# A change to a kernel

A Trainium2 kernel in raw Bass. Each change is traced through the code before it is run; then its result is given, and at the end why.

## The kernel

This version passes the check below. Parts that the changes do not touch are left out, as marked.

~~~python
from contextlib import ExitStack
import numpy as np
import concourse.bass as bass
from concourse import mybir
F32 = mybir.dt.float32
BF16 = mybir.dt.bfloat16
F32R = mybir.dt.float32r
ACT = mybir.ActivationFunctionType
ALU = mybir.AluOpType
AX = mybir.AxisListType.X
P = 128
NSEQ, SEQ, DIM = 8, 512, 128
TOK = NSEQ * SEQ
# ... lines 14 to 16 left out
GROUPS = HEADS * PADH // P
HPG = P // PADH
# ... lines 19 to 23 left out
N_PROBS = 8
# ... lines 25 to 30 left out
DEPTH, HD, WIN = 6, 64, 32
INNER = HEADS * HD
PAIRS = HEADS // 2
HALF_HD = HD // 2
QHEADS = P // HALF_HD
QUADS = HEADS // QHEADS
TOKS = SEQ // 2
STEPS = 2 * QUADS
BLK = 2 * WIN
KEYS = BLK + WIN
NBLK = SEQ // BLK
NB = TOKS // BLK
QK_SCALE = 8.0
DIM_INNER = int(DIM * 4 * 2 / 3)
CHUNKS = [(c, min(P, DIM_INNER - c)) for c in range(0, DIM_INNER, P)]
NC = len(CHUNKS)
MASKED = 1e30
# ... lines 48 to 59 stand in the diff
        wk = sb("s1_wk", [P, GROUPS * P])
        wv = sb("s1_wv", [P, GROUPS * P])
        wo = sb("s1_wo", [P, GROUPS, DIM])
        bq = sb("s1_bq", [P, GROUPS])
        bk = sb("s1_bk", [P, GROUPS])
        bv = sb("s1_bv", [P, GROUPS * P])
        bo = sb("s1_bo", [P, 1])
        mean_w = sb("s1_mean_w", [P, P])
        eps = sb("s1_eps", [P, 1])
        ident = sb("s1_ident", [P, P])
        ident_b = sb("s1_ident_b", [P, P], BF16)
        causal = sb("s1_causal", [P, P])
        causal_b = sb("s1_causal_b", [P, P], BF16)
# ... lines 73 to 77 left out
        q_t = sb("s1_q", [P, SEQ])
        q_split = sb("s1_q_split", [P, SEQ], F32R)
        k_raw = sb("s1_k_raw", [P, SEQ])
        k_t = sb("s1_k", [P, 2, GROUPS, SEQ], F32R)
        q_diag = sb("s1_q_diag", [P, 2, HEADS, SEQ], F32R)
        v = sb("s1_v", [P, 2, QB, GROUPS * P])
        neg_max = sb("s1_neg_max", [P, UNITS])
        den = sb("s1_den", [P, UNITS])
        rden = sb("s1_rden", [P, UNITS])
        probs = sb("s1_probs", [P, N_PROBS, SEQ])
        probs_t = sb("s1_probs_t", [P, 2, HPG, QB, P])
        y_t = sb("s1_y", [P, GROUPS, SEQ])
# ... lines 90 to 96 stand in the diff
                 (bv[:, :], d["a_bv"].partition_broadcast(P)), (bo[:, :], d["a_bo"]),
                 (ident[:, :], d["c_ident"]), (causal[:, :], d["c_causal"]), (own_rows[:, :], d["c_own_rows"])]
        n_loaded = 16 * len(loads)
        block = st.enter_context(nc.Block())
        def seq_of(t, s):
            return t[:, bass.ds(s * SEQ, SEQ)]
        def sequences(eng, prepare, unit, finish):
            def units(s, par, first=False, last=False):
                for t in range(UNITS):
                    unit(s, par, t, first, last)
            prepare(0, 0, 0)
            units(0, 0, first=True)
            with eng.Fori(0, NSEQ // 2 - 1) as pair:
                units(pair * 2 + 1, 1)
                units(pair * 2 + 2, 0)
            units(NSEQ - 1, 1, last=True)
# ... lines 113 to 115 left out
        def event(s, par, t, kind, first):
# ... lines 117 to 119 left out
            if n or i < 0 or g >= GROUPS or i % 3 != kind:
                return None
            return (s, par, g) if early else (s + 1, 1 - par, g)
        def behind(s, par, t, lag, first):
            u = t - lag
            if u >= UNITS or (u < 0 and first):
                return None
            return (s, par, u) if u >= 0 else (s - 1, 1 - par, UNITS + u)
        def on_vector(u):
            return u % HPG == 0
        def pt(u):
            return S["pt_vector"] if on_vector(u) else S["pt_scalar"]
        def pt_count(s, u):
            if on_vector(u):
                return s * SETS + (u // HPG + 1)
            return s * (SETS * (HPG - 1)) + (u // HPG * (HPG - 1) + u % HPG)
        @block.sync
        def _(sp):
# ... lines 138 to 143 stand in the diff
            pool.memset(eps[:, :], EPS).then_inc(S["const_ready"], 1)
            def normalise(s, u):
                n = P * (UNIT_LIST[u][1] + 1)
                pool.wait_ge(S["rden_done"], s * UNITS + (u + 1))
                row = probs[:, u % N_PROBS, 0:n]
                nc.gpsimd.tensor_tensor(row, row, rden[:, u:u + 1].to_broadcast([P, n]), ALU.mult)\
                  .then_inc(S["probs_done"], 1)
            def diag(s, par, h):
                pool.wait_ge(S["q_split"], s * GROUPS + (h // HPG + 1))
                rows = own_rows[:, h % HPG:h % HPG + 1].to_broadcast([P, SEQ])
                nc.gpsimd.tensor_tensor(q_diag[:, par, h, :], q_split[:, :].bitcast(F32), rows, ALU.mult)\
                  .then_inc(S["diag_pool"], 1)
# ... lines 156 to 159 left out
            def unit(s, par, t, first, last):
                if t < UNITS:
                    normalise(s, t)
                if t < UNITS and not last:
# ... lines 164 to 168 left out
        def copy_out(eng_wait, copy, s, u, first):
            nb, of_set = UNIT_LIST[u][1] + 1, u // HPG
            eng_wait(S["tr_done"], s * UNITS + (u + 1))
            if not (first and of_set < 2):
                eng_wait(S["pv_done"], s * SETS + (of_set - 1))
# ... lines 174 to 176 left out
        def _(act):
# ... lines 178 to 186 left out
            def keys(s, par, g):
                wait(act, S["k_split"], s * GROUPS + g)
                act.wait_ge(S["proj_done"], s * PROJECTIONS + (3 * g + 2))
                for dst in (k_raw[:, :], k_t[:, par, g, :]):
                    last = nc.scalar.activation(dst, proj_bank[:, :], ACT.Identity, bias=bk[:, g:g + 1])
                last.then_inc(S["k_ready"], 1)
# ... lines 193 to 201 left out
            def unit(s, par, t, first, last):
# ... lines 203 to 208 left out
                if t < UNITS:
# ... lines 210 to 213 left out
                    nc.scalar.activation(probs[:, t % N_PROBS, 0:n], score_bank[t % 4][:, 0:n], ACT.Exp, scale=-1.0,
                                         bias=neg_max[:, t:t + 1], accum_out=den[:, t:t + 1]).then_inc(S["exp_done"], 1)
                of = behind(s, par, t, PV_LAG + 1, first)
                if of and (of[2] + 1) % (QB * HPG) == 0:
                    g = of[2] // (QB * HPG)
                    act.wait_ge(S["pv_done"], of[0] * SETS + (of[2] + 1) // HPG)
                    if g == 0 and not first:
                        act.wait_ge(S["wo_done"], of[0])
                    nc.scalar.activation(y_t[:, g, :], y_bank[:, :], ACT.Copy).then_inc(S["y_ready"], 1)
# ... lines 223 to 227 left out
                if t < UNITS and not last:
# ... lines 229 to 237 left out
        def _(dve):
# ... lines 239 to 245 left out
            def divide(k, dst):
                dve.wait_ge(S["ln_rstd"], k + 1)
                nc.vector.tensor_tensor(dst, xc[:, :], rstd[:, :], ALU.mult).then_inc(S["ln_xn"], 1)
            def queries(s, g):
# ... lines 250 to 253 left out
                for dst in (q_t[:, :], q_split[:, :]):
                    last = nc.vector.tensor_scalar(dst, proj_bank[:, :], bq[:, g:g + 1], -float(HD1) ** -0.5,
                                                   ALU.add, ALU.mult)
                last.then_inc(S["q_ready"], 1)
            def query_rest(s, g):
                dve.wait_ge(S["q_ready"], s * GROUPS + (g + 1))
                rows = slice(2 * PADH, 3 * PADH)
                nc.vector.tensor_tensor(q_split[rows, :], q_t[rows, :], q_split[rows, :].bitcast(F32), ALU.subtract)\
                  .then_inc(S["q_split"], 1)
            def key_rest(s, par, g):
                dve.wait_ge(S["k_ready"], s * GROUPS + (g + 1))
                rows = slice(PADH, 2 * PADH)
                nc.vector.tensor_tensor(k_t[rows, par, g, :], k_raw[rows, :], k_t[rows, par, g, :].bitcast(F32),
                                        ALU.subtract).then_inc(S["k_split"], 1)
            def values(s, par, b):
                dve.wait_ge(S["proj_done"], s * PROJECTIONS + (3 * b + 3))
                nc.vector.tensor_tensor(v[:, par, b, :], proj_bank[:, :], bv[:, :], ALU.add).then_inc(S["v_ready"], 1)
            def diag(s, par, h):
                dve.wait_ge(S["q_split"], s * GROUPS + (h // HPG + 1))
                nc.vector.tensor_scalar(q_diag[:, par, h, :], q_split[:, :].bitcast(F32),
                                        own_rows[:, h % HPG:h % HPG + 1], None, ALU.mult)\
                  .then_inc(S["diag_vector"], 1)
            def residual(s):
                dve.wait_ge(S["wo_done"], s + 1)
                nc.vector.scalar_tensor_tensor(seq_of(res_sb, s), proj_bank[:, :], bo[:, 0:1], seq_of(res_sb, s),
                                               ALU.add, ALU.add).then_inc(S["res_done"], 1)
            def prepare(s, par, k):
                centre(k, seq_of(res_sb, s))
# ... lines 282 to 288 left out
            def finish(s, k):
                residual(s)
                dve.wait_ge(S["res_done"], s + 1)
                centre(k, seq_of(res_sb, s))
                divide(k, seq_of(u_sb, s))
            def unit(s, par, t, first, last):
                if t < UNITS:
                    n = P * (UNIT_LIST[t][1] + 1)
                    dve.wait_ge(S["score_done"], s * UNITS + (t + 1))
                    nc.vector.tensor_reduce(neg_max[:, t:t + 1], score_bank[t % 4][:, 0:n], AX, ALU.min)\
# ... lines 299 to 307 left out
                if t < UNITS and not first:
                    if t == WO_AT:
                        residual(s - 1)
                    if t == RES_LN_AT:
                        dve.wait_ge(S["res_done"], s)
                        centre(2 * s, seq_of(res_sb, s - 1))
                    if t == RES_LN_AT + 5:
                        divide(2 * s, seq_of(u_sb, s - 1))
                if t < UNITS and not last:
                    if t == X_LN_AT:
                        dve.wait_ge(S["others_loaded"], 16)
                        centre(2 * s + 1, seq_of(res_sb, s + 1))
# ... lines 320 to 339 left out
        def _(pe):
# ... lines 341 to 363 left out
            def output(s):
                pe.wait_ge(S["y_ready"], s * GROUPS + GROUPS)
                for g in range(GROUPS):
                    last = nc.tensor.matmul(proj_bank[:, :], wo[:, g, :], y_t[:, g, :],
                                            start=(g == 0), stop=(g == GROUPS - 1))
                last.then_inc(S["wo_done"], 1)
            def prepare(s, par, k):
                mean(seq_of(res_sb, s))
# ... lines 372 to 375 left out
            def finish(s, k):
                output(s)
                pe.wait_ge(S["res_done"], s + 1)
                mean(seq_of(res_sb, s))
                var(k)
                pe.wait_ge(S["ln_xn"], k + 1)
            def unit(s, par, t, first, last):
                if t < UNITS:
# ... lines 384 to 391 left out
                    nc.tensor.matmul(score_bank[t % 4][:, 0:n], q_diag[:, par, g * HPG + i, b * P:(b + 1) * P],
                                     k_t[:, par, g, 0:n], start=True, stop=False, skip_group_check=True)
                    nc.tensor.matmul(score_bank[t % 4][:, n - P:n], ident_b[:, :], causal_b[:, :],
                                     start=False, stop=True, skip_group_check=True).then_inc(S["score_done"], 1)
# ... lines 396 to 408 left out
                if of and (of[2] + 1) % HPG == 0:
# ... lines 410 to 416 left out
                    if b == 0 and not (first and g == 0):
                        pe.wait_ge(S["y_ready"], us * GROUPS + g)
                    for kb in range(b + 1):
                        for i in range(HPG):
                            done = nc.tensor.matmul(
# ... lines 422 to 424 left out
                                start=(kb == 0), stop=(kb == b), tile_position=(0, PADH * i))
                    done.then_inc(S["pv_done"], 1)
                if t < UNITS and not first:
                    if t == WO_AT:
                        output(s - 1)
                    if t == RES_LN_AT:
                        pe.wait_ge(S["res_done"], s)
                        mean(seq_of(res_sb, s - 1))
                    if t == RES_LN_AT + 3:
                        var(2 * s)
                if t < UNITS and not last:
                    if t == X_LN_AT:
# ... lines 437 to 441 left out
                        mean(seq_of(res_sb, s + 1))
# ... lines 443 to 446 left out
                        queries(of[0], 2 * s + 1, of[2])
                    of = event(s, par, t, KEYS_OF, first)
                    if of:
                        keys(of[0], of[2])
                    of = event(s, par, t, VALUES, first)
                    if of:
                        values(of[0], of[2])
            sequences(pe, prepare, unit, finish)
V_UNITS = [(half, j) for half in range(2) for j in range(NBLK)]
V_PER_STEP = len(V_UNITS) // STEPS
LAG_MIX, LAG_NORM, LAG_SCORE, LAG_VALUE = 1, 2, 3, 4
WO_STEP = LAG_VALUE
# ... lines 459 to 465 stand in the diff
        def sem(name):
            return st.enter_context(nc.semaphore(name))
        proj_ps = st.enter_context(nc.psum_tensor("s2_proj", [P, 2, 2, TOKS], F32))
        bank = [st.enter_context(nc.psum_tensor(f"s2_bank{i}", [P, 512], F32)) for i in range(2, 8)]
        ss_bank, score_bank, v_bank, y_bank = bank[0], bank[1:3], bank[3:5], bank[5]
        up_bank = [tuple(proj_ps[:, i, :, :].rearrange("p a t -> p (a t)") for i in range(2)),
                   (v_bank[0][:, :], v_bank[1][:, :]), (score_bank[0][:, :], score_bank[1][:, :])]
        w_high = sb("s2_w_high", [P, QUADS * 4 * P + INNER], F32R)
        w_rest = sb("s2_w_rest", [P, QUADS * 4 * P + INNER], F32R)
        wqk = [w[:, 0:QUADS * 4 * P].rearrange("p (a b n) -> p a b n", a=QUADS, b=4) for w in (w_high, w_rest)]
        wv = [w[:, QUADS * 4 * P:] for w in (w_high, w_rest)]
        wo = sb("s2_wo", [P, PAIRS, DIM])
# ... lines 478 to 484 left out
        ident = sb("s2_ident", [P, P])
        ident_b = sb("s2_ident_b", [P, P], BF16)
        band_b = sb("s2_band_b", [P, 2, NB * KEYS], BF16)
        same_head = sb("s2_same_head", [P, P])
        mean_w = sb("s2_mean_w", [P, P])
        eps = sb("s2_eps", [P, 1])
        ln_shift = sb("s2_ln_shift", [P, 1])
        xs_raw = sb("s2_xs_raw", [P, WIN + SEQ])
        xs_high = sb("s2_xs_high", [P, WIN + SEQ], F32R)
        xs_rest = sb("s2_xs_rest", [P, WIN + SEQ], F32R)
        v = sb("s2_v", [P, 2, NBLK, INNER // 2])
        sq = sb("s2_sq", [P, 2, 2, TOKS])
# ... lines 497 to 502 stand in the diff
        rden = sb("s2_rden", [P, 2, 2, NB])
        probs = sb("s2_probs", [P, 2, 2, NB, KEYS])
        probs_t = sb("s2_probs_t", [P, 2, NB, 2, BLK])
        y_t = sb("s2_y", [P, PAIRS, SEQ])
        w_raw = y_t[:, :, :].rearrange("p a t -> p (a t)")[:, 0:QUADS * 4 * P + INNER]
        xf = sb("s2_xf", [P, SEQ])
        xc = sb("s2_xc", [P, SEQ])
        rstd = sb("s2_rstd", [P, SEQ])
        xa = sb("s2_xa", [P, TOK])
        v_flat = v[:, :, :, :].rearrange("p a b n -> p (a b n)")
        gate = [v_flat[:, c * SEQ:(c + 1) * SEQ] for c in range(NC)]
        hid = [[v_flat[:, c * SEQ:(c + 1) * SEQ] for c in range((par + 1) * NC, (par + 2) * NC)] for par in range(2)]
        names = ("const_in consts cast zeroed attn_w ffn_w tables w_high w_rest xs_in xs_high xs_rest proj_done sq_done sqadd_done prod_done "
# ... lines 516 to 524 stand in the diff
        def steps(eng, l, body):
            for p in range(STEPS):
                body(l, 0, p, True)
            with eng.Fori(1, NSEQ) as s:
                for p in range(STEPS):
                    body(l, s, p, False)
            for p in range(WO_STEP + 1):
                body(l, NSEQ, p, False)
        def live(s, p, lag, first):
            if first:
                return p >= lag
            return p < lag if isinstance(s, int) else True
        def step_no(l, s, p):
            return l * (NSEQ * STEPS) + s * STEPS + p
        def place(p, lag):
            m = (p - lag) % STEPS
            return m // 2, m % 2, m % 2
        @block.sync
        def _(sp):
            sp.dma_start(ident[:, :], d["c_ident"]).then_inc(S["const_in"], 16)
            sp.dma_start(by_sin[:, :, :, :].rearrange("p a b t -> p (a b t)")[:, 0:2 * NB * KEYS], d["c_band"])\
              .then_inc(S["const_in"], 16)
            sp.dma_start(same_head[:, :], d["c_same_head"]).then_inc(S["const_in"], 16)
            sp.wait_ge(S["zeroed"], 3)
            def layer(l, first):
                def of_layer(name):
                    a = d[name]
                    return (a[0:1] if first else a[bass.ds(l, 1)]).rearrange("o p n -> (o p) n")
                if not first:
                    sp.wait_ge(S["attn_res"], l * NSEQ)
                for dst, src in ((w_raw[:, 0:QUADS * 4 * P], of_layer("f_wqk")),
                                 (w_raw[:, QUADS * 4 * P:], of_layer("f_wv")),
                                 (wo[:, :, :].rearrange("p a n -> p (a n)"), of_layer("f_wo")),
                                 (qk_scale[:, :], of_layer("f_qk_scale")),
                                 (rot_cos[:, :, 0, :], d["c_cos"]), (rot_sin[:, :, 0, :], d["c_sin"])):
# ... lines 560 to 566 stand in the diff
                      .then_inc(S["xs_in"], 16)
                def shifted_ffn(s):
                    at = s * SEQ if isinstance(s, int) else sp.snap(s * SEQ)
                    sp.wait_ge(S["attn_res"], l * NSEQ + s + 1)
                    sp.dma_start(xf[0:64, :], u_sb[0:64, bass.ds(at, SEQ)]).then_inc(S["xf_in"], 16)
                    sp.dma_start(xf[64:128, 1:SEQ], u_sb[64:128, bass.ds(at, SEQ - 1)]).then_inc(S["xf_in"], 16)
                if not first:
                    sp.wait_ge(S["ffn_res"], (l - 1) * NSEQ + 1)
                shifted(0)
                if not first:
                    sp.wait_ge(S["ffn_res"], l * NSEQ)
                for dst, src in ((w1[:, :], of_layer("f_w1")),
# ... lines 579 to 600 stand in the diff
                eng_wait(S["pv_done"], m)
            for h in range(2):
                eng_wait(S["tr_done"], 2 * m + (h + 1))
                copy(probs_t[0:KEYS, h, :, :, :].rearrange("p b h q -> p (b h q)"), score_bank[h][0:KEYS, :])\
                    .then_inc(S["pt_done"], 1)
        @block.gpsimd
        def _(pool):
            pool.memset(xs_raw[:, 0:WIN + 1], 0.0).then_inc(S["zeroed"], 1)
            pool.memset(xf[:, 0:1], 0.0).then_inc(S["zeroed"], 1)
            pool.memset(qk[:, :, :, :, 0:WIN].rearrange("p a i c t -> p (a i c) t"), 0.0).then_inc(S["zeroed"], 1)
            pool.memset(mean_w[:, :], 1.0 / DIM).then_inc(S["consts"], 1)
            pool.memset(eps[:, :], EPS).then_inc(S["consts"], 1)
            pool.memset(ln_shift[:, :], 0.5 * float(np.log(LN_SCALE))).then_inc(S["consts"], 1)
            pool.wait_ge(S["consts"], 3)
            def step(l, s, p, first):
                n = step_no(l, s, p)
                def rotate(half):
                    par = place(p, LAG_MIX)[2]
                    nc.gpsimd.tensor_tensor(rotated[:, par, :, half, :], rotated[:, par, :, half, :],
                                            by_sin[:, :, 1 - half, :], (ALU.subtract, ALU.add)[half])\
                      .then_inc(S["add_done"], 1)
                def normalise(h):
                    m, par = n - LAG_SCORE, place(p, LAG_SCORE)[2]
                    pool.wait_ge(S["rden_done"], 2 * m + (h + 1))
                    part = probs[:, par, h, :, :]
                    by = rden[:, par, h, :].unsqueeze(2).to_broadcast([P, NB, KEYS])
                    nc.gpsimd.tensor_tensor(part, part, by, ALU.mult).then_inc(S["probs_done"], 1)
                if p == 0 and live(s, p, 0, first):
# ... lines 629 to 631 left out
                if live(s, p, LAG_MIX, first):
                    m = n - LAG_MIX
                    pool.wait_ge(S["sq_done"], m + 1)
                    nc.gpsimd.tensor_tensor(sq[:, :, 0, :], sq[:, :, 0, :], sq[:, :, 1, :], ALU.add)\
# ... lines 636 to 639 left out
                if live(s, p, LAG_SCORE, first):
                    normalise(0)
                    normalise(1)
            def tables(l):
                pool.wait_ge(S["attn_w"], l * (16 * N_ATTN_DMA) + 16 * N_ATTN_DMA)
                for half in (1, 0):
                    for i in range(2):
                        by = qk_scale[:, 2 * i + half:2 * i + half + 1].to_broadcast([P, SEQ])
                        for t in (rot_cos, rot_sin):
                            nc.gpsimd.tensor_tensor(t[:, i, half, :], t[:, i, 0, :], by, ALU.mult)\
                              .then_inc(S["tables"], 1)
                    if half:
                        pool.wait_ge(S["tables"], l * 8 + 4)
            tables(0)
            if depth > 1:
                with pool.Fori(0, depth - 1) as l:
# ... lines 656 to 661 left out
            steps(pool, depth - 1, step)
        @block.scalar
        def _(act):
            act.wait_ge(S["consts"], 3)
            def v_unit(l, s, p, i):
                q = p * V_PER_STEP + i
                half, j = V_UNITS[q]
                act.wait_ge(S["v_mm"], (l * NSEQ + s) * len(V_UNITS) + (q + 1))
                nc.scalar.activation(v[0:KEYS, half, j, :], v_bank[i][0:KEYS, :], ACT.Copy).then_inc(S["v_done"], 1)
# ... lines 671 to 678 left out
            def step(l, s, p, first):
                n = step_no(l, s, p)
                full = live(s, p, 0, first)
# ... lines 682 to 685 left out
                if live(s, p, LAG_VALUE, first) and p > 0:
# ... lines 687 to 694 left out
                if live(s, p, LAG_NORM, first):
                    m, par = n - LAG_NORM, place(p, LAG_NORM)[2]
# ... lines 697 to 706 left out
                if live(s, p, LAG_SCORE, first):
                    m, par = n - LAG_SCORE, place(p, LAG_SCORE)[2]
                    if not (first and p < LAG_SCORE + 2):
                        act.wait_ge(S["tr_done"], 2 * m - 2)
                    for h in range(2):
                        act.wait_ge(S["max_done"], 2 * m + (h + 1))
                        for b in range(NB):
                            last = nc.scalar.activation(probs[:, par, h, b, :],
                                                        score_bank[h][:, b * KEYS:(b + 1) * KEYS], ACT.Exp,
                                                        scale=-1.0, bias=neg_max[:, par, h, b:b + 1],
                                                        accum_out=den[:, par, h, b:b + 1])
                        last.then_inc(S["exp_done"], 1)
# ... lines 719 to 728 left out
                if live(s, p, LAG_VALUE, first):
                    m = n - LAG_VALUE
                    quad, half, _ = place(p, LAG_VALUE)
                    act.wait_ge(S["pv_done"], m + 1)
                    if p == LAG_VALUE and not first:
                        act.wait_ge(S["wo_done"], l * NSEQ + s)
                    nc.scalar.activation(y_t[:, 2 * quad:2 * quad + 2, half * TOKS:(half + 1) * TOKS],
# ... lines 736 to 744 left out
            with act.Fori(0, depth) as l:
# ... lines 746 to 754 left out
                with act.Fori(4, NSEQ) as s:
                    ffn_gate(l * NSEQ + s)
        @block.vector
        def _(dve):
            dve.wait_ge(S["const_in"], 48)
            nc.vector.tensor_copy(ident_b[:, :], ident[:, :]).then_inc(S["cast"], 1)
            nc.vector.tensor_copy(band_b[:, :, :].rearrange("p a k -> p (a k)"),
                                  by_sin[:, :, :, :].rearrange("p a b t -> p (a b t)")[:, 0:2 * NB * KEYS])\
# ... lines 763 to 768 left out
            def divide(l, s):
                f = l * NSEQ + s
                dve.wait_ge(S["f_rstd"], f + 1)
                nc.vector.tensor_tensor(xc[:, :], xc[:, :], rstd[:, :], ALU.mult).then_inc(S["f_xn"], 1)
            def scale_shift(l, s):
# ... lines 774 to 776 left out
                nc.vector.tensor_scalar(seq_of(xa, s), xc[:, :], ln_g, ln_b, ALU.mult, ALU.add).then_inc(S["f_xa"], 1)
            def ffn_hidden(f, par):
                for c, (_, m) in enumerate(CHUNKS):
                    dve.wait_ge(S["f_gate"], f * NC + (c + 1))
                    nc.vector.scalar_tensor_tensor(hid[par][c][0:m, :], up_bank[c][0][0:m, :], vec[0:m, 2 + c:3 + c],
                                                   gate[c][0:m, :], ALU.add, ALU.mult).then_inc(S["f_hid"], 1)
            def step(l, s, p, first):
                n = step_no(l, s, p)
                ln = live(s, p, 0, first) and not first
                if ln and p == LN_STEP + 1:
                    centre(l * NSEQ + s - 1)
                norm, score = live(s, p, LAG_NORM, first), live(s, p, LAG_SCORE, first)
                def least(h):
                    m, par = n - LAG_SCORE, place(p, LAG_SCORE)[2]
                    dve.wait_ge(S["score_done"], 2 * m + (h + 1))
                    nc.vector.tensor_reduce(neg_max[:, par, h, :],
                                            score_bank[h][:, 0:NB * KEYS].rearrange("p (b k) -> p b k", k=KEYS),
                                            AX, ALU.min).then_inc(S["max_done"], 1)
                def inverse_sum(h):
                    m, par = n - LAG_SCORE, place(p, LAG_SCORE)[2]
                    dve.wait_ge(S["exp_done"], 2 * m + (h + 1))
                    nc.vector.reciprocal(rden[:, par, h, :], den[:, par, h, :]).then_inc(S["rden_done"], 1)
                if score:
                    least(0)
                if norm:
                    m = n - LAG_NORM
# ... lines 803 to 809 stand in the diff
                if ln and p == LN_STEP + 2:
                    divide(l, s - 1)
                if score:
                    inverse_sum(0)
                if ln and p == LN_STEP + 2:
                    scale_shift(l, s - 1)
                if score:
                    inverse_sum(1)
                if live(s, p, LAG_MIX, first):
                    m, par = n - LAG_MIX, place(p, LAG_MIX)[2]
                    dve.wait_ge(S["ss_done"], m + 1)
                    if not (first and p < LAG_MIX + 2):
                        dve.wait_ge(S["norm_done"], m - 1)
                    nc.vector.tensor_scalar(inv_norm[:, par, :, :].rearrange("p a t -> p (a t)"), ss_bank[:, :],
                                            NORM_FLOOR, None, ALU.max).then_inc(S["guard_done"], 1)
                if live(s, p, 0, first) and p == STEPS - 1:
                    copy_out(dve.wait_ge, nc.vector.tensor_copy, n + 1, 0, False)
                if live(s, p, 0, first):
                    _, half, par = place(p, 0)
                    toks = slice(half * TOKS, (half + 1) * TOKS)
                    dve.wait_ge(S["sq_done"], n + 1)
                    if not (first and p < 2):
                        dve.wait_ge(S["norm_done"], n - 1)
                    nc.vector.tensor_tensor(rotated[:, par, :, :, :], proj_ps[:, :, :, :], rot_cos[:, :, :, toks],
                                            ALU.mult).then_inc(S["prod_done"], 1)
                    if not (first and p == 0):
                        dve.wait_ge(S["add_done"], 2 * n)
                    nc.vector.tensor_tensor(by_sin[:, :, :, :], proj_ps[:, :, :, :], rot_sin[:, :, :, toks],
                                            ALU.mult).then_inc(S["prod_done"], 1)
                if s is NSEQ and p == WO_STEP:
                    ffn_hidden(l * NSEQ, 0)
                if not first and p == WO_STEP:
                    r = l * NSEQ + s
                    dve.wait_ge(S["wo_done"], r)
                    nc.vector.tensor_tensor(seq_of(u_sb, s - 1), y_bank[:, :], seq_of(u_sb, s - 1), ALU.add)\
                      .then_inc(S["attn_res"], 1)
            def ffn_add(f, s):
                dve.wait_ge(S["f_down"], f + 1)
                nc.vector.scalar_tensor_tensor(seq_of(u_sb, s), y_bank[:, :], b2, seq_of(u_sb, s),
                                               ALU.add, ALU.add).then_inc(S["ffn_res"], 1)
# ... lines 850 to 853 left out
            with dve.Fori(0, depth) as l:
# ... lines 855 to 857 left out
                ffn_add(l * NSEQ, 0)
                centre(l * NSEQ + NSEQ - 1)
                ffn_hidden(l * NSEQ + 2, 0)
                ffn_add(l * NSEQ + 1, 1)
                divide(l, NSEQ - 1)
                scale_shift(l, NSEQ - 1)
                ffn_hidden(l * NSEQ + 3, 1)
                ffn_add(l * NSEQ + 2, 2)
                with dve.Fori(2, NSEQ // 2) as s2:
                    for par in range(2):
                        f = l * NSEQ + s2 * 2 + par
                        ffn_hidden(f, par)
# ... lines 870 to 876 stand in the diff
            pe.wait_ge(S["consts"], 3)
            pe.wait_ge(S["cast"], 2)
            def v_unit(l, s, p, i, first):
                q = p * V_PER_STEP + i
                half, j = V_UNITS[q]
                if not (first and p == 0):
                    pe.wait_ge(S["v_done"], (l * NSEQ + s) * len(V_UNITS) + (q - V_PER_STEP + 1))
                toks, cols = slice(j * BLK, j * BLK + KEYS), slice(half * (INNER // 2), (half + 1) * (INNER // 2))
                out_ps = v_bank[i][0:KEYS, :]
                nc.tensor.matmul(out_ps, xs_high[:, toks], wv[0][:, cols], start=True, stop=False)
                nc.tensor.matmul(out_ps, xs_high[:, toks], wv[1][:, cols], start=False, stop=False)
                nc.tensor.matmul(out_ps, xs_rest[:, toks], wv[0][:, cols], start=False, stop=True)\
# ... lines 889 to 895 left out
                  .then_inc(S["f_var"], 1)
            def ffn_up(f, s, c):
                at, m = CHUNKS[c]
                for i in range(2):
                    last = nc.tensor.matmul(up_bank[c][i][0:m, :], w1[:, i * DIM_INNER + at:i * DIM_INNER + at + m],
                                            seq_of(xa, s), start=True, stop=True)
                last.then_inc(S["f_up"], 1)
            def step(l, s, p, first):
                n = step_no(l, s, p)
                full = live(s, p, 0, first)
                if full and p > 0:
                    v_unit(l, s, p, 0, first)
# ... lines 908 to 932 stand in the diff
                if full:
                    v_unit(l, s, p, 1, first)
                if live(s, p, LAG_MIX, first):
                    m = n - LAG_MIX
                    pe.wait_ge(S["sqadd_done"], m + 1)
                    if not (first and p == LAG_MIX):
                        pe.wait_ge(S["guard_done"], m)
                    if full and not first and p == LN_STEP + 1:
                        pe.wait_ge(S["f_xc"], l * NSEQ + s)
                    if full and not first and p == LN_STEP + 2:
                        pe.wait_ge(S["f_log"], l * NSEQ + s)
                    for i in range(2):
                        last = nc.tensor.matmul(ss_bank[:, i * TOKS:(i + 1) * TOKS], same_head[:, :],
                                                sq[:, i, 0, :], start=True, stop=True)
                    last.then_inc(S["ss_done"], 1)
                if full:
                    if not (first and p == 0):
                        pe.wait_ge(S["prod_done"], 2 * n)
                    quad, half, _ = place(p, 0)
                    at = WIN + half * TOKS
                    for i in range(2):
                        for c in range(2):
                            w = [part[:, quad, 2 * i + c, :] for part in wqk]
                            nc.tensor.matmul(proj_ps[:, i, c, :], w[0], xs_high[:, at:at + TOKS], start=True, stop=False)
                            nc.tensor.matmul(proj_ps[:, i, c, :], w[0], xs_rest[:, at:at + TOKS], start=False, stop=False)
                            last = nc.tensor.matmul(proj_ps[:, i, c, :], w[1], xs_high[:, at:at + TOKS],
                                                    start=False, stop=True)
                    last.then_inc(S["proj_done"], 1)
                def values():
                    if live(s, p, LAG_VALUE, first):
                        m = n - LAG_VALUE
                        quad, half, _ = place(p, LAG_VALUE)
                        of = l * NSEQ + s - (1 if p < LAG_VALUE else 0)
                        cols = quad // 2
                        pe.wait_ge(S["pt_done"], 2 * m + 2)
                        pe.wait_ge(S["v_done"], of * len(V_UNITS) + (cols * NBLK + (half + 1) * NB))
                        if p == WO_STEP and not first:
                            pe.wait_ge(S["attn_res"], l * NSEQ + s)
                        elif not (first and p == LAG_VALUE):
                            pe.wait_ge(S["y_done"], m)
                        for pair in range(2):
                            for b in range(NB):
                                for h in range(2):
                                    at = (((quad % 2) * 2 + pair) * 2 + h) * HD
                                    to = pair * TOKS + b * BLK
                                    last = nc.tensor.matmul(
                                        y_bank[HD * h:HD * (h + 1), to:to + BLK],
                                        v[0:KEYS, cols, half * NB + b, at:at + HD],
                                        probs_t[0:KEYS, pair, b, h, :], start=True, stop=True, tile_position=(0, HD * h))
                        last.then_inc(S["pv_done"], 1)
                def transposes():
                    if live(s, p, LAG_SCORE, first):
                        m, par = n - LAG_SCORE, place(p, LAG_SCORE)[2]
                        for h in range(2):
                            pe.wait_ge(S["probs_done"], 2 * m + (h + 1))
                            for b in range(NB):
                                last = nc.tensor.transpose(score_bank[h][0:KEYS, b * P:(b + 1) * P], probs[:, par, h, b, :],
                                                           ident[:, :])
                            last.then_inc(S["tr_done"], 1)
                if not first and p == WO_STEP:
                    if s is NSEQ:
                        ffn_up(l * NSEQ, 0, 2)
                    pe.wait_ge(S["y_done"], step_no(l, s, 0))
                    for a in range(PAIRS):
                        last = nc.tensor.matmul(y_bank[:, :], wo[:, a, :], y_t[:, a, :],
                                                start=(a == 0), stop=(a == PAIRS - 1))
                    last.then_inc(S["wo_done"], 1)
# ... lines 1000 to 1015 left out
            def ffn_down(f, par, first=False):
                if first:
                    pe.wait_ge(S["attn_res"], f + NSEQ)
                else:
                    pe.wait_ge(S["ffn_res"], f)
                for c, (_, m) in enumerate(CHUNKS):
                    pe.wait_ge(S["f_hid"], f * NC + (c + 1))
                    last = nc.tensor.matmul(y_bank[:, :], w2[0:m, c, :], hid[par][c][0:m, :],
                                            start=(c == 0), stop=(c == NC - 1))
                last.then_inc(S["f_down"], 1)
# ... lines 1026 to 1031 left out
            with pe.Fori(0, depth) as l:
                pe.wait_ge(S["attn_w"], l * (16 * N_ATTN_DMA) + 16 * N_ATTN_DMA)
                pe.wait_ge(S["w_rest"], l + 1)
                steps(pe, l, step)
                f = l * NSEQ + NSEQ - 1
                ffn_step(l * NSEQ + 1, 1, 1, True)
                ffn_mean(f)
                ffn_step(l * NSEQ + 2, 2, 0)
                ffn_var(f)
                ffn_step(l * NSEQ + 3, 3, 1)
                with pe.Fori(2, NSEQ // 2) as s2:
                    for par in range(2):
                        ffn_step(l * NSEQ + s2 * 2 + par, s2 * 2 + par, par)
# ... lines 1045 to 1054 stand in the diff
    inv_freq = (f32(1.0) / np.power(f32(10000.0), half / f32(HD))).astype(f32)
    t = np.arange(SEQ, dtype=f32)
    angle = (t[:, None] * inv_freq[None, :]).astype(f32).astype(np.float64)
    base = ((half + f32(0.4 * HD)) / f32(1.4 * HD)).astype(f32)
    power = ((t - SEQ // 2) / f32(WIN // 2)).astype(f32)
    scale = np.power(base[None, :].astype(np.float64), power[:, None].astype(np.float64))
    cos, sin = np.cos(angle), np.sin(angle)
    def table(a):
        return np.concatenate([a.T] * QHEADS, axis=0)
    rot_cos = np.stack([-QK_SCALE * table(cos * scale), table(cos / scale)], axis=1).astype(f32)
    rot_sin = np.stack([-QK_SCALE * table(sin * scale), table(sin / scale)], axis=1).astype(f32)
    causal = np.where(np.arange(P)[None, :] > np.arange(P)[:, None], f32(MASKED), f32(0))
    q, k = np.arange(BLK)[:, None], np.arange(KEYS)[None, :]
    band = np.where((k >= q) & (k <= q + WIN), f32(0), f32(MASKED))
    band = np.tile(band[None, :, None, None, :], (2, 1, 2, NB, 1))
    band[:, :, 0, 0, :WIN] = MASKED
    heads = np.arange(P) // HALF_HD
    return {
        "c_ident": np.eye(P, dtype=f32), "c_causal": causal.astype(f32),
        "c_band": band.reshape(P, 2 * NB * KEYS).astype(f32), "c_cos": rot_cos, "c_sin": rot_sin,
# ... lines 1075 to 1078 left out
def lay_out(i):
# ... lines 1080 to 1087 left out
    qkv = np.asarray(i["L0_ffn_Wqkv"]).reshape(DEPTH, DIM, 3, QUADS, QHEADS, 2, HALF_HD)
    qk_all = qkv[:, :, 0:2].transpose(0, 1, 3, 2, 5, 4, 6)
    q_scale, k_scale = np.asarray(i["L0_ffn_q_scale"]), np.asarray(i["L0_ffn_k_scale"])
    def four(s, half):
        return np.tile(s[:, half * HALF_HD:(half + 1) * HALF_HD], (1, QHEADS))
# ... lines 1093 to 1095 left out
    arrays = {
        "x": np.asarray(i["L0_attn_x"]).reshape(TOK, DIM).T,
# ... lines 1098 to 1106 left out
        "f_qk_scale": np.stack([four(s, half) for s in (q_scale, k_scale) for half in range(2)], axis=2),
# ... lines 1108 to 1114 left out
def kernel(**inputs):
# ... lines 1116 to 1119 left out
    d = {k: nc.dram_tensor(k, a.shape, mybir.dt.from_np(a.dtype), kind="ExternalInput").ap() for k, a in arrays.items()}
    out = nc.dram_tensor("out", (P, TOK), F32, kind="ExternalOutput").ap()
# ... lines 1122 to 1124 left out
~~~

## The check

Each version is built for the chip and then run in the instruction-level simulator with its race detector on. The run must end, and the outputs must be finite and agree with the reference within bounds. A version can fail by a data race, a semaphore race, a deadlock, NaN or inf, wrong values, a read of memory that it has not written, or a refusal by the build. The simulator fills memory that was never written with NaN and refuses most reads of bytes that still belong to an earlier tile.

## Change 1, to the kernel above

~~~diff
--- before.py
+++ after.py
@@ -48,12 +48,13 @@
 def wait(eng, sem, value):
     if not (isinstance(value, int) and value <= 0):
         eng.wait_ge(sem, value)
-def build_stage1(nc, d, res_sb, u_sb):
+def build_stage1(nc, d, kept, u_sb):
     with ExitStack() as st:
         def sb(name, shape, dt=F32):
             return st.enter_context(nc.sbuf_tensor(name, shape, dt))
         def sem(name):
             return st.enter_context(nc.semaphore(name))
+        res_sb = sb("s1_res", [P, TOK])
         bank = [st.enter_context(nc.psum_tensor(f"s1_bank{i}", [P, 512], F32)) for i in range(8)]
         proj_bank, y_bank, tr_bank, score_bank = bank[0], bank[1], bank[2:4], bank[4:8]
         wq = sb("s1_wq", [P, GROUPS * P])
@@ -90,7 +91,7 @@
         names = ("loaded others_loaded const_ready mask_ready ln_mean ln_xc ln_sq ln_var ln_log ln_rstd ln_xn proj_done q_ready "
                  "q_split k_ready k_split "
                  "v_ready diag_vector diag_pool score_done max_done exp_done rden_done probs_done tr_done pt_vector pt_scalar "
-                 "pv_done y_ready wo_done res_done").split()
+                 "pv_done y_ready wo_done res_done kept").split()
         S = {n: sem("s1_" + n) for n in names}
         loads = [(res_sb[:, 0:SEQ], d["x"][:, 0:SEQ]), (wq[:, :], d["a_wq"]), (wk[:, :], d["a_wk"]), (wv[:, :], d["a_wv"]),
                  (wo[:, :, :], d["a_wo"]), (bq[:, :], d["a_bq"]), (bk[:, :], d["a_bk"]),
@@ -138,6 +139,10 @@
             for dst, src in loads:
                 sp.dma_start(dst, src).then_inc(S["loaded"], 16)
             sp.dma_start(res_sb[:, SEQ:], d["x"][:, SEQ:]).then_inc(S["others_loaded"], 16)
+            for s in range(NSEQ):
+                sp.wait_ge(S["res_done"], s + 1)
+                sp.dma_start(kept[:, s * SEQ:(s + 1) * SEQ], res_sb[:, s * SEQ:(s + 1) * SEQ]).then_inc(S["kept"], 16)
+            sp.wait_ge(S["kept"], 16 * NSEQ)
         @block.gpsimd
         def _(pool):
             pool.memset(mean_w[:, :], 1.0 / DIM).then_inc(S["const_ready"], 1)
@@ -459,7 +464,7 @@
 LN_STEP = WO_STEP + 1
 LN_SCALE = 2.0 ** 16
 NORM_FLOOR = 1e-24
-def build_stage2(nc, d, res_sb, u_sb, out, depth):
+def build_stage2(nc, d, kept, u_sb, out, depth):
     with ExitStack() as st:
         def sb(name, shape, dt=F32):
             return st.enter_context(nc.sbuf_tensor(name, shape, dt))
@@ -497,6 +502,7 @@
         by_sin = sb("s2_by_sin", [P, 2, 2, TOKS])
         rotated = sb("s2_rotated", [P, 2, 2, 2, TOKS])
         inv_norm = sb("s2_inv_norm", [P, 2, 2, TOKS])
+        normed = sb("s2_normed", [P, 2, 2, 2, TOKS])
         qk = sb("s2_qk", [P, 2, 2, 2, WIN + SEQ])
         neg_max = sb("s2_neg_max", [P, 2, 2, NB])
         den = sb("s2_den", [P, 2, 2, NB])
@@ -516,9 +522,11 @@
                  "add_done ss_done guard_done log_done inv_done norm_done score_done max_done exp_done "
                  "rden_done probs_done tr_done pt_done v_mm v_done pv_done y_done wo_done attn_res "
                  "xf_in f_mean f_xc f_sq f_var f_log f_rstd f_xn f_xa f_up f_gate f_hid f_down ffn_res "
-                 "sum_done stored").split()
+                     "placed_even placed_odd kept_in sum_done stored").split()
         S = {n: sem("s2_" + n) for n in names}
         N_ATTN_DMA, N_FFN_DMA = 6, 3
+        PLACED = ("placed_even", "placed_odd")
+        N_PLACE = 16 * 2 * QHEADS
         block = st.enter_context(nc.Block())
         def seq_of(t, s):
             return t[:, bass.ds(s * SEQ, SEQ)]
@@ -560,7 +568,7 @@
                     sp.dma_start(dst, src).then_inc(S["attn_w"], 16)
                 def shifted(s):
                     at = s * SEQ if isinstance(s, int) else sp.snap(s * SEQ)
-                    if not isinstance(s, int):
+                    if not (isinstance(s, int) and s == 0):
                         sp.wait_ge(S["xs_rest"], l * NSEQ + s)
                     sp.dma_start(xs_raw[0:64, WIN:WIN + SEQ], u_sb[0:64, bass.ds(at, SEQ)]).then_inc(S["xs_in"], 16)
                     sp.dma_start(xs_raw[64:128, WIN + 1:WIN + SEQ], u_sb[64:128, bass.ds(at, SEQ - 1)])\
@@ -579,22 +587,50 @@
                                  (w2[:, :, :].rearrange("p a n -> p (a n)"), of_layer("f_w2")),
                                  (vec[:, :], of_layer("f_vec"))):
                     sp.dma_start(dst, src).then_inc(S["ffn_w"], 16)
-                with sp.Fori(1, NSEQ) as s:
-                    shifted(s)
-                    shifted_ffn(s - 1)
+                def place_step(s, p, first):
+                    if not live(s, p, LAG_NORM, first):
+                        return
+                    m = step_no(l, s, p) - LAG_NORM
+                    quad, toks, par = place(p, LAG_NORM)
+                    at = WIN + toks * TOKS
+                    sp.wait_ge(S["norm_done"], m + 1)
+                    if not (first and p < LAG_NORM + 4):
+                        sp.wait_ge(S["score_done"], 2 * m - 4)
+                    for c in range(2):
+                        for head in range(QHEADS):
+                            row = HD * (head % 2) + HALF_HD * c
+                            sp.dma_start(qk[row:row + HALF_HD, quad % 2, :, head // 2, at:at + TOKS],
+                                         normed[HALF_HD * head:HALF_HD * (head + 1), par, :, c, :])\
+                              .then_inc(S[PLACED[par]], 16)
+                def sequence(s, first, last):
+                    for p in range(STEPS):
+                        place_step(s, p, first)
+                        if p == 2 and not last:
+                            shifted(s + 1)
+                        if p == WO_STEP + 1 and not first:
+                            shifted_ffn(s - 1)
+                sequence(0, True, False)
+                with sp.Fori(1, NSEQ - 1) as s:
+                    sequence(s, False, False)
+                sequence(NSEQ - 1, False, True)
+                for p in range(LAG_NORM):
+                    place_step(NSEQ, p, False)
                 shifted_ffn(NSEQ - 1)
             layer(0, True)
             if depth > 1:
                 with sp.Fori(1, depth) as l:
                     layer(l, False)
+            sp.wait_ge(S["attn_res"], depth * NSEQ)
+            sp.dma_start(y_t[:, :, :].rearrange("p a t -> p (a t)"), kept).then_inc(S["kept_in"], 16)
             sp.wait_ge(S["sum_done"], 1)
-            sp.dma_start(out, res_sb[:, :]).then_inc(S["stored"], 16)
+            sp.dma_start(out, u_sb[:, :]).then_inc(S["stored"], 16)
             sp.wait_ge(S["stored"], 16)
         def write_qk(p):
-            quad, toks, par = place(p, LAG_NORM)
-            at = WIN + toks * TOKS
+            par = place(p, LAG_NORM)[2]
             by = inv_norm[:, par, :, :].unsqueeze(2).to_broadcast([P, 2, 2, TOKS])
-            return nc.vector.tensor_tensor(qk[:, quad % 2, :, :, at:at + TOKS], rotated[:, par, :, :, :], by, ALU.mult)
+            return nc.vector.tensor_tensor(normed[:, par, :, :, :], rotated[:, par, :, :, :], by, ALU.mult)
+        def placed(l, s, p, lag):
+            return (l * (NSEQ * STEPS // 2) + s * (STEPS // 2) + ((p - lag) // 2 + 1)) * N_PLACE
         def copy_out(eng_wait, copy, n, p, first):
             m = n - LAG_VALUE
             if not (first and p == LAG_VALUE):
@@ -803,7 +839,7 @@
                     dve.wait_ge(S["inv_done"], m + 1)
                     dve.wait_ge(S["add_done"], 2 * m + 2)
                     if not (first and p < LAG_NORM + 2):
-                        dve.wait_ge(S["score_done"], 2 * m - 2)
+                        dve.wait_ge(S[PLACED[p % 2]], placed(l, s, p, LAG_NORM + 2))
                     write_qk(p).then_inc(S["norm_done"], 1)
                 if score:
                     least(1)
@@ -870,7 +906,9 @@
                         ffn_add(f - 1, s2 * 2 + par - 1)
                 ffn_add(l * NSEQ + NSEQ - 1, NSEQ - 1)
             dve.wait_ge(S["ffn_res"], depth * NSEQ)
-            nc.vector.tensor_tensor(res_sb[:, :], res_sb[:, :], u_sb[:, :], ALU.add).then_inc(S["sum_done"], 1)
+            dve.wait_ge(S["kept_in"], 16)
+            nc.vector.tensor_tensor(u_sb[:, :], y_t[:, :, :].rearrange("p a t -> p (a t)"), u_sb[:, :], ALU.add)\
+              .then_inc(S["sum_done"], 1)
         @block.tensor
         def _(pe):
             pe.wait_ge(S["const_in"], 48)
@@ -908,25 +946,22 @@
                 if live(s, p, LAG_SCORE, first):
                     m = n - LAG_SCORE
                     quad, half, par = place(p, LAG_SCORE)
-                    pe.wait_ge(S["norm_done"], m + 1)
-                    if not (first and p == LAG_SCORE):
-                        pe.wait_ge(S["pt_done"], 2 * m)
+                    pe.wait_ge(S[PLACED[par]], placed(l, s, p, LAG_SCORE))
                     for h in range(2):
+                        if not (first and p == LAG_SCORE):
+                            pe.wait_ge(S["pt_done"], 2 * m + (h - 1))
                         nc.tensor.matmul(score_bank[h][:, 0:NB * KEYS], ident_b[:, :], band_b[:, half, :],
                                          start=True, stop=False, skip_group_check=True)
-                    for b in range(NB):
-                        at = half * TOKS + b * BLK
-                        for c in range(2):
+                        for b in range(NB):
+                            at = half * TOKS + b * BLK
                             for i in range(2):
-                                for h in range(2):
-                                    rows = slice((2 * h + i) * HALF_HD, (2 * h + i + 1) * HALF_HD)
-                                    last = nc.tensor.matmul(
-                                        score_bank[h][HD * i:HD * (i + 1), b * KEYS:(b + 1) * KEYS],
-                                        qk[rows, quad % 2, 0, c, WIN + at:WIN + at + BLK],
-                                        qk[rows, quad % 2, 1, c, at:at + KEYS], start=False, stop=(b == NB - 1 and c == 1),
-                                        skip_group_check=True, tile_position=((2 * h + i) * HALF_HD, HD * i))
-                                    if b == NB - 1 and c == 1 and i == 1:
-                                        last.then_inc(S["score_done"], 1)
+                                rows = slice(HD * i, HD * (i + 1))
+                                last = nc.tensor.matmul(
+                                    score_bank[h][rows, b * KEYS:(b + 1) * KEYS],
+                                    qk[rows, quad % 2, 0, h, WIN + at:WIN + at + BLK],
+                                    qk[rows, quad % 2, 1, h, at:at + KEYS], start=False, stop=(b == NB - 1),
+                                    skip_group_check=True, tile_position=(HD * i, HD * i))
+                        last.then_inc(S["score_done"], 1)
                 if full and p == 0:
                     pe.wait_ge(S["xs_rest"], l * NSEQ + s + 1)
                     v_unit(l, s, p, 0, first)
@@ -1045,10 +1080,10 @@
                 ffn_down(l * NSEQ + NSEQ - 1, 1)
 def program(nc, d, out, depth=DEPTH):
     with ExitStack() as ctx:
-        res_sb = ctx.enter_context(nc.sbuf_tensor("res", [P, TOK], F32))
+        kept = nc.dram_tensor("kept", (P, TOK), F32, kind="Internal").ap()
         u_sb = ctx.enter_context(nc.sbuf_tensor("u", [P, TOK], F32))
-        build_stage1(nc, d, res_sb, u_sb)
-        build_stage2(nc, d, res_sb, u_sb, out, depth)
+        build_stage1(nc, d, kept, u_sb)
+        build_stage2(nc, d, kept, u_sb, out, depth)
 def shape_constants():
     f32 = np.float32
     half = np.arange(0, HD, 2, dtype=f32)
~~~

### Trace

1. The diff, hunk by hunk.
 - `build_stage1` takes `kept` and allocates `s1_res` itself.
 - Stage 1 gains the semaphore `kept`.
 - The stage 1 `sync` block stores `res_sb` to `kept` in eight DMAs.
 - `build_stage2` takes `kept`.
 - A buffer `normed` [P,2,2,2,TOKS] is added.
 - Semaphores `placed_even`, `placed_odd`, `kept_in` and the constants `PLACED`, `N_PLACE` are added.
 - `shifted` changes its condition for waiting on `xs_rest`.
 - The sync layer loop becomes `place_step`/`sequence`. `write_qk` targets `normed`, and `placed` computes counts. The final sum uses `y_t` and `u_sb`.
 - The vector engine waits on `PLACED` instead of `score_done` before `write_qk`.
 - The final add waits on `kept_in`.
 - PE scores wait on `PLACED` and use 64-row matmuls, with a per-bank `pt_done` wait.
 - `program` makes `kept` an Internal DRAM tensor.

2. Constants. `v_bank[i]` is used with i = 0 and 1, and there are 16 `V_UNITS`, so `V_PER_STEP` = 2 and STEPS = 8. Then QUADS = 4, HEADS = 16, INNER = 1024, PAIRS = 8, and `y_t` is 8·512 = 4096 = TOK wide, matching `kept`. `normed` costs 8 KiB per partition while 16 KiB of `res` leaves stage 2, so space falls there. In stage 1 `res` only changes its scope.

3. Stage 1 store. Can `res_sb` be read too early or freed too soon? Each DMA follows `sp.wait_ge(S["res_done"], s + 1)`, and `residual` is the only later writer of that slice. All eight share one semaphore, but the sole wait is for the full `16 * NSEQ` = 128, which only all of them can reach. Closed by that wait, before the block ends.

4. Layout in `place_step`. Each of eight DMAs moves [32, 2, 256] from `normed[32*head.., par, :, c, :]` to `qk[HD*(head%2)+32*c.., quad%2, :, head//2, at:at+256]`; shapes agree. PE reads rows `HD*i` with index `h`, which is head 2h+i, both c halves contracted over 64 rows. That equals the two removed 32-row matmuls. Tile (64i, 64i) fits both the SBUF start and the PSUM start. The mask matmul still opens each bank with `start=True`. Arithmetic is preserved.

5. Counts. Eight DMAs times 16 is 128 = `N_PLACE`. `placed(l,s,p,lag)` is (32l + 4s + (p-lag)//2 + 1)·128, the number of same-parity steps through n-lag. For l=0, s=0, p=3, lag 3: 128 on even. For p=4 it is 128 on odd. For s=1, p=0: (4 + (-2) + 1)·128 = 384, steps 1, 3, 5 on odd: right, since m = 5.

6. Could DMAs of step m+2 meet the wait meant for m? The Trainium skill's DMA page warns that two in-flight DMAs sharing a semaphore can do so. Here step m+2's DMAs wait for `norm_done`, and vector runs that normalisation only after `placed(l, s, p, LAG_NORM + 2)`, the full count of m. Same-parity steps never overlap, so this closes. The same wait guards `normed[par]` against overwrite.

7. `qk` reuse. Step m overwrites the slot of m-4; the half-1 score of m-3 also reads columns 256..287 of half 0. The wait `score_done >= 2*m - 4` covers steps through m-3. For m=4 the value is 4, steps 0 and 1. Sufficient. The removed vector wait on `score_done` is replaced by this one on sync.

8. Bank reuse. `pt_done >= 2*m + (h - 1)`: for h=0, 2m-1 is the first copy of step m-1; for h=1, 2m is the second. This matches the `copy_out` order over h.

9. Does sync issue every step's placement? `steps` on the other engines calls its body with `True` for s=0, a `Fori` register for s=1..7, then the int NSEQ for the tail. `live` relies on that: `return p < lag if isinstance(s, int) else True`. An int s with first False therefore means "tail only". Sync runs `sequence(0, True, False)`, then `sp.Fori(1, NSEQ - 1)` for s=1..6, then `sequence(NSEQ - 1, False, True)` with s the Python int 7.

10. First trip, s=0, first: `p >= 2`, so p=2..7 place m=0..5. Middle trips, register s: all eight p, m=8s-2..8s+5; s=6 ends at m=53. For s=7 as an int: `live(7, p, 2, False)` is p < 2, so only p=0 and 1 place m=54 and 55. At p=2..7 `place_step` returns at `if not live(s, p, LAG_NORM, first): return`. Steps m=56..61 are never issued in that call.

11. Do later lines make them up? The tail `place_step(NSEQ, p, False)` covers p=0,1 only, m=62 and 63. Nothing else increments `placed_even` or `placed_odd`. So the even count stands at 28·128 = 3584 after m=54.

12. Following the others in layer 0: PE has s=7 as a register, so at p=3 it scores m=56 and waits for (28 + 0 + 1)·128 = 3712 on `placed_even`. Sync meanwhile reaches p=5 and calls `shifted_ffn(6)`, which waits `attn_res` >= 7. That value comes from vector at (s=7, p=4), after `wo_done` of 7, which PE raises at its step p=4, behind the blocked step 3. PE waits for sync and sync waits for PE. Vector also stops: `least(0)` at p=3 needs the score of m=56.

13. Even if sync got past, its next placement would be m=62, whose `norm_done` of 63 vector cannot reach. The cycle is on every schedule.

14. Remaining places. For s=0..6, `shifted(s+1)` at p=2 waits for `xs_rest` of s+1, needed already for the projections of s, so it adds no cycle. `shifted_ffn(s-1)` at p=5 follows `attn_res` from vector step 4. The PE mean stands in lines left out after the score code, and its position is not decisive here. The final `kept` load into `y_t` follows `attn_res` >= 48, after PE's last `y_t` read, and the add waits for 16 on `kept_in`.

15. Weighing: buffers, layout and counts hold, and no earlier race or illegal operand appears. The int argument 7 makes `live` drop six placements in the first layer's last sequence, which should leave PE and sync waiting on each other for ever. The forecast is a deadlock.

Verdict before the run: it deadlocks (chance of passing: 4 in 100).

### Result

The version deadlocked.

~~~text
DeadlockException: Deadlock detected!
simulate(): machine quiescent with 16 timeline(s) still parked — deadlock:
  Core 0: DVE waits for PE, PE waits for SP, SP waits for DVE.
  The program has branches, so an instruction said to be still to come may never run.
  Core 0: DVE is stuck at I-10969 (TensorReduce, kernel.py:828): s2_score_done (Sem154) is 112 and must be >= 113. PE I-11493 (Matmult, kernel.py:959) adds 1 on each pass of its loop, and PE is stuck in that loop at I-12236; 31 more instructions would add to it.
  Core 0: PE is stuck at I-12236 (RegisterAlu, just before kernel.py:953): s2_placed_eve
~~~

## Trying a fix

Steps 9 to 12 found this. The message's `s2_score_done` 112 covers m=0..55, and 113 needs m=56, whose placement sync dropped. PE's line is cut at `s2_placed_eve`. The repair must issue all eight placements at the int `s` 7 and still skip p=0,1 at s=0.

~~~diff
--- before.py
+++ after.py
@@ -589,5 +589,5 @@
                     sp.dma_start(dst, src).then_inc(S["ffn_w"], 16)
                 def place_step(s, p, first):
-                    if not live(s, p, LAG_NORM, first):
+                    if first and p < LAG_NORM:
                         return
                     m = step_no(l, s, p) - LAG_NORM
~~~

Sync now places m=0..5 at s=0, eight steps in each of the sequences 1 to 7, and m=62, 63 in the tail, which itself stops at `LAG_NORM`. That is 64 per layer, 32 per parity, as `placed` assumes at every layer start. No buffer or semaphore is added. The remaining risk is code not reached before: layer changes, where the early waits are skipped, and the final load of `kept`. Their printed waits appear sufficient, so a pass is likely. Chance of passing: 88 in 100.

The patched version passed the check.

The pass confirms that the placement sequence of every layer completes in the simulator, with later layers and the final load of `kept`; the patched version was not run on a chip. It cures the fault, adds no wait beyond those of the placements that it restores, and gives up no part of the change. The run does not test each early wait alone. `live` could be mended instead, by testing for `NSEQ` rather than for any integer.

## Why change 1 failed

`live` reads every Python integer that comes with `first` False as the tail call: `return p < lag if isinstance(s, int) else True`. The new call `sequence(NSEQ - 1, False, True)` breaks that convention.

In the kernel before the change `live` was safe: `steps` passes an integer only as the first sequence or as `NSEQ`.

The missing increments are missing from the program itself, so a chip would hang too (not run); the Trainium skill's page on debugging hangs lists unsatisfiable semaphore waits as a cause.

The trace in hindsight. The forecast was right. Steps 9 and 10 decided it, and the counts of steps 11 and 12 hold. The wait for `attn_res` >= 7 in step 12 fits "SP waits for DVE". Step 2 infers eight steps from the `v_unit` calls because the value of `HEADS` is left out; 112 = 2·56 agrees. Step 14 leaves the PE mean in left-out lines. The patched version's pass shows that the remaining placement counts and buffer reuse held in the simulator.

To carry over. When a change peels a loop's last trip into a call with a Python integer, check every helper that branches on `isinstance(s, int)`, and count the increments of each producer trip against the consumer's waits.
